# A change to a kernel

A Trainium2 kernel in Tile for eight cores. Each change is traced through the code before it is run; then its result is given, and at the end why.

## The reference

~~~python
import numpy as np
import jax
import jax.numpy as jnp
def _softmax(x, axis=-1):
    return jax.nn.softmax(x, axis=axis)
def _gelu(x):
    return jax.nn.gelu(x, approximate=True)
def _silu(x):
    return jax.nn.silu(x)
def _sigmoid(x):
    return jax.nn.sigmoid(x)
def _layernorm(x, axis=-1, eps=1e-5):
    m = jnp.mean(x, axis=axis, keepdims=True)
    v = jnp.var(x, axis=axis, keepdims=True)
    return (x - m) / jnp.sqrt(v + eps)
def _scatter_add(tgt, idx, src, axis=0):
    return tgt.at[idx].add(src)
def _segment_sum(src, seg, n):
    return jax.ops.segment_sum(src, seg, n)
kernel_name = 'mk_conv_seq_d1_conv_nchw256_124839'
def setup_float32(seed: int = 0):
    np.random.seed(seed)
    _w = jnp.asarray
    def _rec_inputs():
        import jax
        import jax.numpy as jnp
        _gk = jax.random.key(0)
        x = 7.22e-05 + 1 * jax.random.normal(jax.random.fold_in(_gk, 1), (32, 256, 32, 32), jnp.float32)
        return x
    x = _rec_inputs()
    def _L0_conv_setup():
        import jax, jax.numpy as jnp
        import numpy as np
        EPS = 1e-05
        GROUPS = 8
        def group_norm(x, w, b):
            B, C, H, W = x.shape
            xg = x.reshape(B, GROUPS, C // GROUPS, H, W)
            mu = xg.mean(axis=(2, 3, 4), keepdims=True)
            var = xg.var(axis=(2, 3, 4), keepdims=True)
            xn = ((xg - mu) * jax.lax.rsqrt(var + EPS)).reshape(B, C, H, W)
            return xn * w[None, :, None, None] + b[None, :, None, None]
        key = jax.random.key(0)
        ks = jax.random.split(key, 6)
        B, C, H, W = (32, 256, 32, 32)
        x = jax.random.normal(ks[0], (B, C, H, W), dtype=jnp.float32)
        norm_w = jnp.ones((C,), dtype=jnp.float32)
        norm_b = jnp.zeros((C,), dtype=jnp.float32)
        qkv_w = jax.random.normal(ks[1], (3 * C, C), dtype=jnp.float32) * C ** (-0.5)
        proj_w = jax.random.normal(ks[2], (C, C), dtype=jnp.float32) * C ** (-0.5)
        proj_b = jnp.zeros((C,), dtype=jnp.float32)
        return {'x': x, 'norm_w': norm_w, 'norm_b': norm_b, 'qkv_w': qkv_w, 'proj_w': proj_w, 'proj_b': proj_b}
    _L0_conv_all = _L0_conv_setup()
    _L0_conv_in = {k: v for k, v in _L0_conv_all.items() if k in ('norm_w', 'norm_b', 'qkv_w', 'proj_w', 'proj_b', )}
    del _L0_conv_all
    return {
        "x": x,
        "L0_conv_norm_w": _L0_conv_in["norm_w"],
        "L0_conv_norm_b": _L0_conv_in["norm_b"],
        "L0_conv_qkv_w": _L0_conv_in["qkv_w"],
        "L0_conv_proj_w": _L0_conv_in["proj_w"],
        "L0_conv_proj_b": _L0_conv_in["proj_b"],
    }
def reference_float32(x, L0_conv_norm_w, L0_conv_norm_b, L0_conv_qkv_w, L0_conv_proj_w, L0_conv_proj_b):
    import jax
    import jax.numpy as jnp
    def _L0_conv_ref(x, norm_w, norm_b, qkv_w, proj_w, proj_b):
        import jax, jax.numpy as jnp
        import numpy as np
        EPS = 1e-05
        GROUPS = 8
        def group_norm(x, w, b):
            B, C, H, W = x.shape
            xg = x.reshape(B, GROUPS, C // GROUPS, H, W)
            mu = xg.mean(axis=(2, 3, 4), keepdims=True)
            var = xg.var(axis=(2, 3, 4), keepdims=True)
            xn = ((xg - mu) * jax.lax.rsqrt(var + EPS)).reshape(B, C, H, W)
            return xn * w[None, :, None, None] + b[None, :, None, None]
        B, C, H, W = x.shape
        N = H * W
        h = group_norm(x, norm_w, norm_b)
        qkv = jnp.einsum('oc,bchw->bohw', qkv_w, h)
        q, k, v = jnp.split(qkv, 3, axis=1)
        q = q.reshape(B, C, N).transpose(0, 2, 1)
        k = k.reshape(B, C, N)
        v = v.reshape(B, C, N).transpose(0, 2, 1)
        attn = jnp.einsum('bnc,bcm->bnm', q, k) * C ** (-0.5)
        attn = jax.nn.softmax(attn, axis=-1)
        out = jnp.einsum('bnm,bmc->bnc', attn, v)
        out = out.transpose(0, 2, 1).reshape(B, C, H, W)
        proj = jnp.einsum('oc,bchw->bohw', proj_w, out) + proj_b[None, :, None, None]
        return x + proj
    def _gn(v, G=32, eps=1e-5):
        B_, C_, H_, W_ = v.shape
        g = v.reshape(B_, G, C_ // G, H_, W_)
        m = jnp.mean(g, axis=(2, 3, 4), keepdims=True)
        s = jnp.var(g, axis=(2, 3, 4), keepdims=True)
        return ((g - m) / jnp.sqrt(s + eps)).reshape(v.shape)
    def _ln_c(v, eps=1e-6):
        m = jnp.mean(v, axis=1, keepdims=True)
        s = jnp.var(v, axis=1, keepdims=True)
        return (v - m) / jnp.sqrt(s + eps)
    def _ln_t(v, eps=1e-5):
        m = jnp.mean(v, axis=-1, keepdims=True)
        s = jnp.var(v, axis=-1, keepdims=True)
        return (v - m) / jnp.sqrt(s + eps)
    def _to_tokens(v):
        B_, C_, H_, W_ = v.shape
        return v.reshape(B_, C_, H_ * W_).transpose(0, 2, 1)
    def _from_tokens(t, like):
        B_, C_, H_, W_ = like.shape
        return t.transpose(0, 2, 1).reshape(B_, C_, H_, W_)
    x = _L0_conv_ref(x, L0_conv_norm_w, L0_conv_norm_b, L0_conv_qkv_w, L0_conv_proj_w, L0_conv_proj_b)
    return x
_drawn_inputs = setup_float32
def setup_float32(seed=0):
    import zlib
    import numpy as np
    out = dict(_drawn_inputs(seed))
    spreads = {'L0_conv_norm_w': (1.0, 0.2), 'L0_conv_norm_b': (0.0, 0.1), 'L0_conv_proj_b': (0.0, 0.1)}
    factors = {}
    for name, (base, spread) in spreads.items():
        noise = np.random.default_rng([zlib.crc32(name.encode()), seed]).standard_normal(out[name].shape)
        drawn = base * np.exp(spread * noise) if base else spread * noise
        out[name] = jnp.asarray(drawn.astype(out[name].dtype))
    for name, factor in factors.items():
        out[name] = (out[name] * factor).astype(out[name].dtype)
    return out
def setup_inputs():
    return {k: jnp.asarray(v).astype(jnp.bfloat16) for k, v in setup_float32(0).items()}
def reference(**inputs):
    out = reference_float32(**{k: v.astype(jnp.float32) for k, v in inputs.items()})
    return jax.tree.map(lambda v: v.astype(jnp.bfloat16), out)
~~~

## The kernel

This version passes the check below.

~~~python
import concourse.bass as bass
import concourse.tile as tile
from concourse import mybir
from concourse.kernels.custom_comms.operand import get_peer_info
from concourse.kernels.custom_comms.mesh import tile_mesh_allgather_device
from concourse.libnrt import ArmIdentity
BF16 = mybir.dt.bfloat16
F32 = mybir.dt.float32
I32 = mybir.dt.int32
ALU = mybir.AluOpType
ACT = mybir.ActivationFunctionType
ENG = mybir.EngineType
AX = mybir.AxisListType
NCORES = 8
C = 256
N = 1024
NIMG = 4
NH = 2
HN = N // NH
CT = 2
MT = N // 128
NS = MT // 2
EPS = 1e-5
SPLIT = (4, 5, 6, 7, 8, 9)
Z_HI = 2.0 ** 60
Z_LO = 2.0 ** -60
def input_shard_spec():
    return {"x": (("core_a", "core_b", "hbm"), None, None, None)}
def _phys_of_logical():
    return {ArmIdentity(k, n=128).logical: ArmIdentity(k, n=128).pa for k in range(128)}
def kernel(tc, ins, outs):
    nc = tc.nc
    x, out = ins["x"], outs[0]
    xv = x.rearrange("b (t p) h w -> b p t (h w)", p=128)
    xd = x.rearrange("b (t p) h w -> b t p (h w)", p=128)
    ov = out.rearrange("b (t p) h w -> b p t (h w)", p=128)
    orv = out.rearrange("(r i) (t p) h w -> i t p r (h w)", p=128, i=NIMG)
    phys = _phys_of_logical()
    blocks = [(i, h, 0, HN) for i in range(NIMG - 1) for h in range(NH)]
    blocks += [(NIMG - 1, h, q0, HN // 2) for h in range(NH) for q0 in (0, HN // 2)]
    NB = len(blocks)
    chunks = [(b, 0, CT) for b in range(NB) if b not in SPLIT]
    chunks += [(b, c2, 1) for b in SPLIT for c2 in range(CT)]
    chunks.sort()
    chunk_of = {(b, c0 + cn - 1): k for k, (b, c0, cn) in enumerate(chunks)}
    with (
        tc.sbuf_pool(name="const", bufs=1) as const,
        tc.sbuf_pool(name="xs", bufs=NIMG) as xs,
        tc.sbuf_pool(name="work", bufs=2) as work,
        tc.sbuf_pool(name="small", bufs=2) as small,
        tc.psum_pool(name="ps_s", bufs=2) as ps_s,
        tc.psum_pool(name="ps_o", bufs=2) as ps_o,
        tc.psum_pool(name="ps_g", bufs=2) as ps_g,
    ):
        recv = const.tile([128, NCORES - 1, NIMG, NH, CT, HN], BF16, name="recv")
        every = const.tile([128, NCORES, 1], F32, name="every")
        bad = const.tile([128, 1], F32, name="bad")
        with (
            tc.collective(
                replica_groups=[list(range(NCORES))], shared_outs=[recv[:], every[:]],
                sems=len(chunks) + 1
            ) as cc,
            tc.manual_schedule(engines={ENG.PE, ENG.DVE, ENG.Activation, ENG.SP, ENG.Pool}),
        ):
            xt = [xs.tile([128, NH, CT, HN], BF16, name="xt") for _ in range(NIMG)]
            wqkv = const.tile([128, 6, C], BF16, name="wqkv")
            wqkv_v = ins["L0_conv_qkv_w"].rearrange("(t p) c -> p t c", p=128)
            wp = const.tile([128, CT, C], BF16, name="wp")
            vecs = const.tile([128, 3, CT], BF16, name="vecs")
            def load_x(eng, i, h):
                eng.dma_start(out=xt[i][:, h], in_=xv[i][:, :, h * HN:(h + 1) * HN])
            nc.scalar.preload_act_table_set("natural_log_exp_and_others")
            for h in range(NH):
                for ct in range(CT):
                    nc.sync.dma_start(out=xt[0][:, h, ct], in_=xv[0][:, ct, h * HN:(h + 1) * HN])
            nc.sync.dma_start(out=wqkv[:, 0:4, :], in_=wqkv_v[:, 0:4, :])
            for k, nm in enumerate(("L0_conv_norm_w", "L0_conv_norm_b", "L0_conv_proj_b")):
                nc.gpsimd.dma_start(
                    out=vecs[:, k, :], in_=ins[nm].rearrange("(t p) -> p t", p=128))
            nc.sync.dma_start(
                out=wp[:], in_=ins["L0_conv_proj_w"].rearrange("(t p) c -> p t c", p=128))
            nc.sync.dma_start(out=wqkv[:, 4:6, :], in_=wqkv_v[:, 4:6, :])
            for i in range(1, NIMG):
                for h in range(NH):
                    load_x(nc.sync, i, h)
            ones = const.tile([128, 512], BF16, name="ones")
            nc.vector.memset(ones[:], 1.0)
            ident = const.tile([128, 128], BF16, name="ident")
            nc.gpsimd.memset(ident[:], 0.0)
            nc.gpsimd.affine_select(
                out=ident[:], in_=ident[:], compare_op=ALU.not_equal, fill=1.0, base=0,
                pattern=[[-1, 128]], channel_multiplier=1)
            gmat = const.tile([128, 128], F32, name="gmat")
            nc.vector.memset(gmat[:], 0.0)
            for g in range(4):
                nc.vector.memset(gmat[32 * g:32 * g + 32, 32 * g:32 * g + 32], 1.0 / 64.0)
            mhalf = const.tile([128, CT], F32, name="mhalf")
            nc.vector.memset(mhalf[:], -0.5)
            zlim = const.tile([128, 2], F32, name="zlim")
            nc.gpsimd.memset(zlim[:, 0:1], -Z_HI)
            nc.gpsimd.memset(zlim[:, 1:2], Z_LO)
            vecf = const.tile([128, 3, CT], F32, name="vecf")
            def warm(k):
                ps = ps_s.tile([128, 2, HN], F32, name="s")
                for _ in range(k):
                    nc.tensor.matmul(ps[:, 0, :], ones[:, :128], ones[:], start=True, stop=True)
            hs, gs, vs, norms = {}, {}, {}, {}
            def norm_stats(i, h, cts=range(CT)):
                if i not in norms:
                    norms[i] = {"st": small.tile([128, NH, CT, 6], F32, name="st"),
                                "mv": small.tile([128, NH, CT, 2], F32, name="mv")}
                for ct in cts:
                    nc.vector.bn_stats(norms[i]["st"][:, h, ct, :], xt[i][:, h, ct, :])
            def norm_stats_act(i, h, ct):
                mv = norms[i]["mv"]
                junk = small.tile([128, HN], BF16, name="junk")
                nc.scalar.activation(junk[:], xt[i][:, h, ct, :], ACT.Square, scale=HN ** -0.5,
                                     accum_out=mv[:, h, ct, 1:2])
                nc.scalar.activation(junk[:], xt[i][:, h, ct, :], ACT.Identity, scale=1.0 / HN,
                                     accum_out=mv[:, h, ct, 0:1])
            def norm_pre(i, eng, parts):
                st = norms[i]["st"][:].rearrange("p h t s -> p (h t) s")
                mv = norms[i]["mv"][:].rearrange("p h t s -> p (h t) s")
                for k in range(parts):
                    nc.vector.bn_aggr(mv[:, k, :], st[:, k])
                sq = small.tile([128, NH * CT], F32, name="sq")
                eng.tensor_tensor(sq[:, :parts], mv[:, :parts, 0], mv[:, :parts, 0], ALU.mult)
                eng.tensor_tensor(mv[:, :parts, 1], mv[:, :parts, 1], sq[:, :parts], ALU.add)
            def norm_mm(i):
                ps = ps_g.tile([128, CT, 2], F32, name="ps")
                for h in range(NH):
                    nc.tensor.matmul(ps[:].rearrange("p t s -> p (t s)"), gmat[:],
                                     norms[i]["mv"][:, h].rearrange("p t s -> p (t s)"),
                                     start=h == 0, stop=h == NH - 1)
                norms[i]["ps"] = ps
            def norm_post(i, eng):
                gm = small.tile([128, CT, 2], F32, name="gm")
                (nc.vector.tensor_copy if i == 0 else nc.scalar.copy)(gm[:], norms[i]["ps"][:])
                var = small.tile([128, CT], F32, name="var")
                eng.tensor_tensor(var[:], gm[:, :, 0], gm[:, :, 0], ALU.mult)
                eng.tensor_tensor(var[:], gm[:, :, 1], var[:], ALU.subtract)
                eng.tensor_scalar(var[:], var[:], 0.0, EPS, ALU.max, ALU.add)
                rstd = small.tile([128, CT], F32, name="rstd")
                nc.gpsimd.tensor_tensor(rstd[:], var[:], mhalf[:], ALU.pow)
                ab = small.tile([128, 2, CT], F32, name="ab")
                eng.tensor_tensor(ab[:, 0], rstd[:], vecf[:, 0], ALU.mult)
                eng.tensor_tensor(ab[:, 1], gm[:, :, 0], ab[:, 0], ALU.mult)
                eng.tensor_tensor(ab[:, 1], vecf[:, 1], ab[:, 1], ALU.subtract)
                norms[i]["ab"] = ab
                hs[i] = work.tile([128, CT, N], BF16, name="h_sb")
            def norm_apply(i, ct, halves, on_act=False):
                ab = norms[i]["ab"]
                h0, h1 = halves
                o = hs[i][:, ct, h0 * HN:h1 * HN].rearrange("p (h n) -> p h n", h=h1 - h0)
                if on_act:
                    nc.scalar.activation(o, xt[i][:, h0:h1, ct, :], ACT.Identity,
                                         scale=ab[:, 0, ct:ct + 1], bias=ab[:, 1, ct:ct + 1])
                else:
                    nc.vector.tensor_scalar(o, xt[i][:, h0:h1, ct, :], ab[:, 0, ct:ct + 1],
                                            ab[:, 1, ct:ct + 1], ALU.mult, ALU.add)
            def gproj(i, k, evac, spare=False):
                if k == 0:
                    gs[i] = work.tile([128, CT, N], BF16, name="g_sb")
                h, c2 = divmod(k, CT)
                ps = (ps_o.tile([128, 512], F32, name="po") if spare else
                      ps_g.tile([128, 512], F32, name="ps"))
                for ct in range(CT):
                    nc.tensor.matmul(ps[:], msb[:, ct, c2 * 128:(c2 + 1) * 128],
                                     hs[i][:, ct, h * HN:(h + 1) * HN],
                                     start=ct == 0, stop=ct == 1)
                evac(gs[i][:, c2, h * HN:(h + 1) * HN], ps[:])
            def vproj(i, k, evac):
                if k == 0:
                    vs[i] = work.tile([128, MT, C], BF16, name="v_sb")
                ps = ps_g.tile([128, 512], F32, name="ps")
                for q in range(2):
                    mt = 2 * k + q
                    for ct in range(CT):
                        nc.tensor.matmul(ps[:, q * C:(q + 1) * C],
                                         hs[i][:, ct, mt * 128:(mt + 1) * 128],
                                         wvp[:, ct, :], start=ct == 0, stop=ct == 1)
                evac(vs[i][:, 2 * k:2 * k + 2, :].rearrange("p m c -> p (m c)"), ps[:])
            pts, pss, rzs, pos = {}, {}, {}, {}
            def cols(b):
                i, h, q0, w = blocks[b]
                return i, h, slice(q0, q0 + w), w, 1024 // w
            def wide(dt, k, w, size, name):
                t = work.tile([128, size], dt, name=name)
                return t[:, :k * w].rearrange("p (k w) -> p k w", w=w)
            def scores(b, j):
                i, h, qs, w, kt = cols(b)
                if j == 0:
                    pts[b] = wide(BF16, MT, w, MT * HN, "pt")
                pt = pts[b]
                ps = ps_s.tile([128, kt, w], F32, name="s")
                for k in range(kt):
                    mt = kt * j + k
                    for ct in range(CT):
                        nc.tensor.matmul(ps[:, k, :], hs[i][:, ct, mt * 128:(mt + 1) * 128],
                                         gs[i][:, ct, h * HN + qs.start:h * HN + qs.stop],
                                         start=ct == 0, stop=ct == 1)
                nc.scalar.activation(pt[:, kt * j:kt * (j + 1), :], ps[:], ACT.Exp,
                                     scale=C ** -0.5)
            def tree(b, kt):
                while kt > 1:
                    kt //= 2
                    w = cols(b)[3]
                    s1 = wide(BF16, kt, w, HN, "s1")
                    nc.vector.tensor_tensor(s1[:], pss[b][:, 0:kt], pss[b][:, kt:2 * kt], ALU.add)
                    pss[b] = s1
            def keysum(b, j):
                w, kt = cols(b)[3:]
                pt = pts[b]
                if j == 1:
                    pss[b] = wide(BF16, kt, w, N, "sm")
                    nc.vector.tensor_tensor(pss[b][:], pt[:, 0:kt], pt[:, kt:2 * kt], ALU.add)
                elif j > 1:
                    nc.vector.tensor_tensor(pss[b][:], pss[b][:], pt[:, kt * j:kt * (j + 1)],
                                            ALU.add)
                if kt * (j + 1) == MT:
                    tree(b, kt)
            zbad = const.tile([128, NB, 2], F32, name="zbad")
            def zcheck(b, pz):
                for k in range(2):
                    junk = small.tile([128, HN], BF16, name="zjunk")
                    nc.scalar.activation(junk[:, :pz.shape[-1]], pz[:], ACT.Relu,
                                         scale=1.0 - 2.0 * k, bias=zlim[:, k:k + 1],
                                         accum_out=zbad[:, b, k:k + 1])
            def zsum(b, more=()):
                w = cols(b)[3]
                pz = ps_g.tile([128, w], F32, name="ps")
                parts = [pss[b][:, 0], *more]
                for k, part in enumerate(parts):
                    nc.tensor.matmul(pz[:], ones[:, :128], part, start=k == 0,
                                     stop=k == len(parts) - 1)
                lz = wide(F32, 1, w, HN, "lz")[:, 0]
                nc.scalar.activation(lz, pz[:], ACT.Ln)
                rz = wide(F32, 1, w, HN, "rz")[:, 0]
                nc.scalar.activation(rz, lz, ACT.Exp, scale=-1.0)
                rzs[b] = rz
                zcheck(b, pz)
            def pv(b, c2, m0, m1):
                i, h, qs, w, kt = cols(b)
                if m0 == 0:
                    pos[b, c2] = ps_o.tile([128, w], F32, name="po")
                for mt in range(m0, m1):
                    nc.tensor.matmul(pos[b, c2][:], vs[i][:, mt, c2 * 128:(c2 + 1) * 128],
                                     pts[b][:, mt, :], start=mt == 0, stop=mt == MT - 1)
            def finish(b, c2, eng=nc.vector):
                i, h, qs, w, kt = cols(b)
                t = wide(F32, 1, w, HN, "t")[:, 0]
                nc.vector.tensor_tensor(t, pos[b, c2][:], rzs[b], ALU.mult)
                o = xt[i][:, h, c2, qs]
                if b < NB - 2:
                    eng.scalar_tensor_tensor(o, t, vecf[:, 2, c2:c2 + 1], o, ALU.add, ALU.add)
                else:
                    eng.tensor_tensor(o, t, xpb[:, c2, qs], ALU.add)
                if (b, c2) in chunk_of:
                    send(chunk_of[b, c2])
            def send(k):
                b, c0, cn = chunks[k]
                i, h, qs, w, kt = cols(b)
                cs = slice(c0, c0 + cn)
                for arm in tc.SwitchCoreId([ENG.Pool, ENG.SP], n=128):
                    rank = arm.logical % NCORES
                    dst = phys[arm.logical - rank]
                    if rank != 0:
                        p = get_peer_info(arm.pa, dst)
                        cc.remote_dma(
                            recv[:, rank - 1, i, h, cs, qs], xt[i][:, h, cs, qs], remote_sem=cc.sems[k],
                            pid=p.peer_pid, routing_id=p.peer_routing_id,
                            dma_engine_mask=p.peer_dma_mask)
                    else:
                        inc = sum(
                            bin(get_peer_info(phys[arm.logical + r], dst).peer_dma_mask).count("1")
                            for r in range(1, NCORES))
                        if k == 0:
                            cc.wait_entry_barrier(synchronizes=[])
                        ohs = slice(h * HN + qs.start, h * HN + qs.stop)
                        nc.sync.dma_start(out=ov[i][:, cs, ohs], in_=xt[i][:, h, cs, qs])
                        cc.wait_inc(cc.sems[k], inc, acquire=[recv[:, :, i, h, cs, qs]])
                        for c2 in range(c0, c0 + cn):
                            nc.sync.dma_start(out=orv[i, c2][:, 1:, ohs],
                                              in_=recv[:, :, i, h, c2, qs])
            act_evac = nc.scalar.copy
            dve_evac = nc.vector.tensor_copy
            warm(9)
            norm_stats(0, 0)
            norm_stats(0, 1, (0,))
            norm_stats_act(0, 1, 1)
            norm_pre(0, nc.vector, 3)
            nc.vector.tensor_copy(vecf[:], vecs[:])
            msb = const.tile([128, CT, C], BF16, name="msb")
            ps = ps_g.tile([128, 512], F32, name="ps")
            for ct in range(CT):
                for ot in range(CT):
                    nc.tensor.matmul(ps[:, ct * C:(ct + 1) * C],
                                     wqkv[:, ot, ct * 128:(ct + 1) * 128],
                                     wqkv[:, 2 + ot, :], start=ot == 0, stop=ot == 1)
            nc.scalar.copy(msb[:].rearrange("p t c -> p (t c)"), ps[:])
            norm_mm(0)
            norm_post(0, nc.vector)
            wpt = const.tile([128, CT, C], BF16, name="wpt")
            pt_ = ps_g.tile([128, 1024], BF16, name="ps")
            for ot in range(CT):
                for c2 in range(CT):
                    nc.tensor.transpose(pt_[:, (2 * ot + c2) * 128:(2 * ot + c2 + 1) * 128],
                                        wp[:, c2, ot * 128:(ot + 1) * 128], ident[:])
            nc.scalar.copy(wpt[:].rearrange("p t c -> p (t c)"), pt_[:, :512])
            warm(7)
            wvp = const.tile([128, CT, C], BF16, name="wvp")
            ps = ps_g.tile([128, 512], F32, name="ps")
            for ct in range(CT):
                for ot in range(CT):
                    nc.tensor.matmul(ps[:, ct * C:(ct + 1) * C],
                                     wqkv[:, 4 + ot, ct * 128:(ct + 1) * 128],
                                     wpt[:, ot, :], start=ot == 0, stop=ot == 1)
            norm_apply(0, 0, (0, 1))
            norm_apply(0, 1, (0, 1))
            nc.scalar.copy(wvp[:].rearrange("p t c -> p (t c)"), ps[:])
            norm_apply(0, 0, (1, 2), on_act=True)
            norm_apply(0, 1, (1, 2))
            for k in range(4):
                gproj(0, k, act_evac if k % 2 else dve_evac, spare=k > 1)
            xpb = const.tile([128, CT, HN], F32, name="xpb")
            for c2 in range(CT):
                nc.gpsimd.tensor_scalar(xpb[:, c2], xt[NIMG - 1][:, NH - 1, c2],
                                        vecf[:, 2, c2:c2 + 1], None, ALU.add)
            for b in range(NB - 1):
                i, h, qs, w, kt = cols(b)
                ns = MT // kt
                nxt = i + 1
                first = h == 0 and qs.start == 0
                for j in range(ns):
                    scores(b, j)
                    if first and nxt < NIMG and j == (2 if b == 0 else 0):
                        norm_mm(nxt)
                        norm_post(nxt, nc.gpsimd)
                    s0, s1 = 4 * j // ns, 4 * (j + 1) // ns
                    for s in range(s0, s1):
                        if first:
                            vproj(i, s, act_evac)
                        elif nxt < NIMG:
                            for k in ((), (0,), (1,), (2, 3))[s] if b == 1 else (s,):
                                gproj(nxt, k, act_evac)
                        if b > 0:
                            c2, q = divmod(s, 2)
                            if s == 1:
                                zsum(b - 1)
                            pv(b - 1, c2, q * 4, (q + 1) * 4)
                            if s == 1:
                                finish(b - 1, 0)
                    if first and nxt < NIMG:
                        if b == 0 and j < NH:
                            norm_stats(nxt, j)
                        if b == 0 and j == 1:
                            norm_pre(nxt, nc.gpsimd, NH * CT)
                        if j == 3 or b > 0 and j == 2:
                            for ct in range(CT) if b == 0 else (j - 2,):
                                norm_apply(nxt, ct, (0, NH))
                    elif not first and nxt + 1 < NIMG:
                        if j < NH:
                            norm_stats(nxt + 1, j)
                        elif j == NH:
                            norm_pre(nxt + 1, nc.gpsimd, NH * CT)
                    keysum(b, j)
                if b > 0:
                    finish(b - 1, 1)
            b = NB - 1
            half = MT // 2
            scores(b, 0)
            pv(b - 1, 0, 0, MT)
            pv(b - 1, 1, 0, half)
            zsum(b - 1)
            pv(b - 1, 1, half, MT)
            pss[b] = pts[b][:, 0:half]
            tree(b, half)
            finish(b - 1, 0)
            scores(b, 1)
            finish(b - 1, 1)
            pv(b, 0, 0, half)
            pv(b, 1, 0, half)
            zsum(b, [pts[b][:, mt] for mt in range(half, MT)])
            pv(b, 0, half, MT)
            finish(b, 0)
            pv(b, 1, half, MT)
            finish(b, 1)
            nc.vector.tensor_reduce(bad[:], zbad[:], AX.XY, ALU.max)
            cc.remote_dma_broadcast_einops(
                every[:], bad[:], remote_sem=cc.sems[len(chunks)], repeat="R p f -> S p R f")
            cc.wait_inc(cc.sems[len(chunks)], 16, acquire=[every[:]])
            flag = const.tile([128, 2], F32, name="flag")
            nc.vector.tensor_reduce(flag[:, 0:1], every[:], AX.XY, ALU.max)
            flagi = const.tile([128, 1], I32, name="flagi")
            nc.vector.tensor_scalar(flagi[:], flag[:, 0:1], 0.0, None, ALU.is_gt)
        redo = nc.values_load(flagi[0:1, 0:1], min_val=0, max_val=1,
                              skip_runtime_bounds_check_because="the result of a comparison")
        with tc.If(redo, preferred_fallthrough_block=False):
            flat = recv[:].rearrange("p a b c d e -> p (a b c d e)")
            n = NH * CT * HN
            with tc.For_i(0, NIMG) as img:
                i = 0
                norms.clear()
                xf = xs.tile([128, CT, N], BF16, name="xt")
                xt[i] = xf[:].rearrange("p c (h n) -> p h c n", h=NH)
                for ct in range(CT):
                    nc.gpsimd.dma_start(
                        out=xf[:, ct],
                        in_=xd[bass.ds(img, 1), ct].rearrange("b p n -> p (b n)"))
                for h in range(NH):
                    norm_stats(i, h)
                norm_pre(i, nc.vector, NH * CT)
                norm_mm(i)
                norm_post(i, nc.vector)
                for ct in range(CT):
                    norm_apply(i, ct, (0, NH))
                for k in range(4):
                    gproj(i, k, dve_evac)
                    vproj(i, k, act_evac)
                with tc.For_i(0, N, 128) as q0:
                    qs = bass.ds(q0, 128)
                    ps = ps_s.tile([128, 2, HN], F32, name="s")
                    for k in range(2):
                        for ct in range(CT):
                            nc.tensor.matmul(ps[:, k, :], gs[i][:, ct, qs],
                                             hs[i][:, ct, k * HN:(k + 1) * HN],
                                             start=ct == 0, stop=ct == 1)
                    mx = small.tile([128, 4], F32, name="mx")
                    nc.vector.tensor_reduce(mx[:, 0:1], ps[:], AX.XY, ALU.max)
                    nc.vector.tensor_scalar(mx[:, 1:2], mx[:, 0:1], -(C ** -0.5), None, ALU.mult)
                    p_sb = work.tile([128, N], BF16, name="sm")
                    nc.scalar.activation(p_sb[:], ps[:].rearrange("p k q -> p (k q)"), ACT.Exp,
                                         scale=C ** -0.5, bias=mx[:, 1:2], accum_out=mx[:, 2:3])
                    nc.vector.reciprocal(mx[:, 3:4], mx[:, 2:3])
                    nc.vector.tensor_scalar(p_sb[:], p_sb[:], mx[:, 3:4], None, ALU.mult)
                    pt_ = ps_g.tile([128, N], BF16, name="ps")
                    for mt in range(MT):
                        nc.tensor.transpose(pt_[:, mt * 128:(mt + 1) * 128],
                                            p_sb[:, mt * 128:(mt + 1) * 128], ident[:])
                    pt = wide(BF16, MT, 128, MT * HN, "pt")
                    nc.scalar.copy(pt.rearrange("p m q -> p (m q)"), pt_[:])
                    po = ps_o.tile([128, CT, 128], F32, name="po")
                    for c2 in range(CT):
                        for mt in range(MT):
                            nc.tensor.matmul(po[:, c2], vs[i][:, mt, c2 * 128:(c2 + 1) * 128],
                                             pt[:, mt, :], start=mt == 0, stop=mt == MT - 1)
                        nc.vector.scalar_tensor_tensor(
                            xf[:, c2, qs], po[:, c2], vecf[:, 2, c2:c2 + 1], xf[:, c2, qs],
                            ALU.add, ALU.add)
                nc.gpsimd.tensor_copy(flat[:, bass.ds(img * n, n)],
                                      xf[:].rearrange("p c n -> p (c n)"))
            for i in range(NIMG):
                a = NIMG * n + (i % 3) * NCORES * n
                got = flat[:, a:a + NCORES * n].rearrange("p (r f) -> p r f", r=NCORES)
                tile_mesh_allgather_device(
                    tc, got, flat[:, i * n:(i + 1) * n], "R p f -> S p R f",
                    replica_groups=[list(range(NCORES))])
                got = got.rearrange("p r (c n) -> p r c n", c=CT)
                for c2 in range(CT):
                    nc.gpsimd.dma_start(out=orv[i, c2], in_=got[:, :, c2])
~~~

## The check

Each version is built for the chip and then run in the instruction-level simulator with its race detector on. The run must end, and the outputs must be finite and agree with the reference within bounds. A version can fail by a data race, a semaphore race, a deadlock, NaN or inf, wrong values, a read of memory that it has not written, or a refusal by the build. The simulator fills memory that was never written with NaN and refuses most reads of bytes that still belong to an earlier tile. Tile gives a tile its slot at its first write; tiles of one tag take their slots in the order in which the code first writes them, while other ready work may be reordered; a deadlock over slots is found when the kernel is built.

## Change 1, to the kernel above

~~~diff
--- before.py
+++ after.py
@@ -236,7 +236,7 @@
                 lz = wide(F32, 1, w, HN, "lz")[:, 0]
                 nc.scalar.activation(lz, pz[:], ACT.Ln)
                 rz = wide(F32, 1, w, HN, "rz")[:, 0]
-                nc.scalar.activation(rz, lz, ACT.Exp, scale=-1.0)
+                nc.scalar.activation(rz, lz, ACT.Exp, scale=-0.9)
                 rzs[b] = rz
                 zcheck(b, pz)
             def pv(b, c2, m0, m1):
~~~

### Trace

1. The diff has one hunk with one changed line, in `zsum`: the immediate `scale` of the second activation goes from `-1.0` to `-0.9`. It touches the values in the `rz` tile (tag "rz", pool `work`, `[128, HN]` F32, bufs 2). No shape, tag, bank, semaphore, index or engine changes.

2. Legality. `nc.scalar.activation(rz, lz, ACT.Exp, scale=-0.9)` carries a float immediate as before. The Trainium skill's ScalarE page says ACTIVATE computes `func(scale * in + bias)` with scale and bias as immediates or per-partition pointers. The preloaded set `natural_log_exp_and_others` holds both Exp and Ln, and the function is unchanged. Nothing here gives the build a reason to refuse.

3. Order and slots. `lz` is written by Ln from `pz` and read by Exp. `rz` is written by Exp, stored in `rzs[b]`, and read in `finish(b, 0)` and `finish(b, 1)`. Accessors, their order and their count are the same for b = 0, for b = 5 and for the last b = 9, with NB = 3·2 + 4 = 10. No wait or increment moves, so no race or deadlock arises from this line.

4. What value does `rz` hold? `zsum` puts into `pz` the column sum over all keys: `ones[:, :128]` as stationary operand and `pss[b][:, 0]` as moving operand, after `keysum` and `tree` have folded 8 key tiles of 128. For the last block, `tree(b, half)` folds four tiles and `more` brings the other four. So `pz` is z, the full softmax denominator over 1024 keys. Then `lz` = ln z and `rz` = exp(-0.9 ln z) = z^-0.9, which is (1/z)·z^0.1.

5. Could z be near 1, which would make the factor z^0.1 harmless? `scores` writes `pt` as Exp of the score times `C ** -0.5`, with no maximum subtracted. Weights are drawn with std 256^-0.5 and the normalised input has std near 1, so q and k have entries near unit variance and the scaled score has std near 1. The typical sum is then about 1024·e^0.5, roughly 1690; ln z is about 7.4, and z^0.1 is about 2.1. Even with every score at 0, z would be 1024 and the factor 2.0. The suspicion stands: attention is about doubled.

6. Is the factor undone later? `finish` computes `nc.vector.tensor_tensor(t, pos[b, c2][:], rzs[b], ALU.mult)` and then adds the bias `vecf[:, 2, ...]` and the residual, or `xpb`, which holds both. `pos` is V, with the projection folded in through `wvp`, times unnormalised `pt`. No later normalisation exists, so the projected attention term reaches `send` and the output multiplied by about 2.1, for all ten blocks.

7. Does the fallback replace the result? `zcheck(b, pz)` tests `pz`, not `rz`: Relu of z - 2^60 and of 2^-60 - z. For z near 1690 both are zero, `bad` is 0, the maximum over `every` is 0, and `flagi` is 0. The `tc.If(redo, ...)` body, with its own `nc.vector.reciprocal`, is therefore skipped, and the wrong output stays.

8. Is the error large enough against the residual x of std 1? The projected term has several parts. Averaging over about 1024/e ≈ 377 effective keys leaves std near 0.05. The query-dependent shift of the mean is about 0.06. `L0_conv_norm_b`, drawn with spread 0.1, passes through the v and projection weights and adds about 0.1 to every position. Together that is about 0.13. The excess of 1.1 times this is an error of std about 0.14, with extremes of several tenths over 8 million elements. A bf16 rounding of x near 1 is at most about 0.004. The bounds themselves are not printed, but the error is some tens of times the rounding and about 14 % of the output's spread.

9. NaN or inf? Exp of -0.9·7.4 is about 0.0013, finite. Products with `pos` are finite and F32 until written to `xt` as BF16. Nothing overflows.

10. Weighing. The only fault is numerical and certain on every schedule: each softmax is divided by z^0.9 instead of z, and the guard looks at z, which is in range. The build and the run should end without complaint, and the comparison with the reference should fail. The remaining doubt is that the unprinted bounds might be loose enough to admit an error of about 14 % next to the dominant residual. The forecast is finite wrong values.

Verdict before the run: it gives wrong values (chance of passing: 7 in 100).

### Result

The version gave wrong values.

~~~text
AssertionError: relative error 1.653645e-01 > 2e-2
assert 0.16536450342175335 < 0.02
~~~

## Why change 1 failed

Another version passed the same check. Against the failing version:

~~~diff
--- before.py
+++ after.py
@@ -58,7 +58,7 @@
         with (
             tc.collective(
                 replica_groups=[list(range(NCORES))], shared_outs=[recv[:], every[:]],
-                sems=len(chunks) + 1
+                sems=len(chunks) + 2
             ) as cc,
             tc.manual_schedule(engines={ENG.PE, ENG.DVE, ENG.Activation, ENG.SP, ENG.Pool}),
         ):
@@ -236,7 +236,7 @@
                 lz = wide(F32, 1, w, HN, "lz")[:, 0]
                 nc.scalar.activation(lz, pz[:], ACT.Ln)
                 rz = wide(F32, 1, w, HN, "rz")[:, 0]
-                nc.scalar.activation(rz, lz, ACT.Exp, scale=-0.9)
+                nc.scalar.activation(rz, lz, ACT.Exp, scale=-1.0)
                 rzs[b] = rz
                 zcheck(b, pz)
             def pv(b, c2, m0, m1):
@@ -257,6 +257,14 @@
                     eng.tensor_tensor(o, t, xpb[:, c2, qs], ALU.add)
                 if (b, c2) in chunk_of:
                     send(chunk_of[b, c2])
+            sent = cc.sems[len(chunks) + 1]
+            def sends_done():
+                for arm in tc.SwitchCoreId([ENG.Pool], n=128):
+                    rank = arm.logical % NCORES
+                    if rank != 0:
+                        p = get_peer_info(arm.pa, phys[arm.logical - rank])
+                        cc.wait_inc(sent, len(chunks) * bin(p.peer_dma_mask).count("1"),
+                                    acquire_for_writing=[t[:] for t in xt], block_collective=True)
             def send(k):
                 b, c0, cn = chunks[k]
                 i, h, qs, w, kt = cols(b)
@@ -268,7 +276,7 @@
                         p = get_peer_info(arm.pa, dst)
                         cc.remote_dma(
                             recv[:, rank - 1, i, h, cs, qs], xt[i][:, h, cs, qs], remote_sem=cc.sems[k],
-                            pid=p.peer_pid, routing_id=p.peer_routing_id,
+                            local_sem=sent, pid=p.peer_pid, routing_id=p.peer_routing_id,
                             dma_engine_mask=p.peer_dma_mask)
                     else:
                         inc = sum(
@@ -388,6 +396,7 @@
             nc.vector.tensor_reduce(bad[:], zbad[:], AX.XY, ALU.max)
             cc.remote_dma_broadcast_einops(
                 every[:], bad[:], remote_sem=cc.sems[len(chunks)], repeat="R p f -> S p R f")
+            sends_done()
             cc.wait_inc(cc.sems[len(chunks)], 16, acquire=[every[:]])
             flag = const.tile([128, 2], F32, name="flag")
             nc.vector.tensor_reduce(flag[:, 0:1], every[:], AX.XY, ALU.max)
~~~

`zsum` forms the softmax reciprocal as Exp of a scaled logarithm: `nc.scalar.activation(lz, pz[:], ACT.Ln)`, then `nc.scalar.activation(rz, lz, ACT.Exp, scale=-0.9)`. By the ScalarE page's `out = func(scale * in + bias)` this stores z^-0.9 where 1/z is needed, so each attention column is too large by z^0.1. With z estimated near 1690 (not run) the factor is about 2.1.

`finish` multiplies `pos[b, c2][:]` by `rzs[b]` and then only adds bias and residual, so nothing divides the factor out. `zcheck(b, pz)` tests `pz`, which is in range, so the `tc.If(redo, ...)` body with its exact `nc.vector.reciprocal` would likely be skipped. The result is finite and wrong: 1.653645e-01 against the bound 2e-2.

The hunk that puts back `scale=-1.0` cures it. The other hunks, with `local_sem=sent` and `sends_done()`, deal with when `xt` may be rewritten after the sends and do not touch these values.

A chip would be harmed too: it evaluates the same Exp, and the deciding rule comes from the code and the ScalarE page's formula.

The trace in hindsight. The forecast was right. Steps 4 and 6 decided it: `rz` holds z^-0.9, and no later line normalises. Step 7 closed the one escape, since `zcheck` reads `pz`. The numbers recount: 1024·e^0.5 is about 1688, ln of it 7.43, the factor 2.10, and exp(-0.9·7.43) about 0.0012. Step 8 rested on a guess for the attention term's spread, about 0.13, and on bounds not printed; the message gives 0.165 relative error against 0.02, close to its 14 %, and settles that doubt.

To carry over. When a constant inside a Ln-then-Exp reciprocal changes, raise a typical sum to the new power, then check whether any later line renormalises and whether the kernel's own guard reads the changed value or only its input.
